# A change to a kernel

A Trainium2 kernel in raw Bass. Each change is traced through the code before it is run; then its result is given, and at the end why.

## The inputs

From the reference program:

~~~python
kernel_name = 'mk_conv_attn_hybrid_d2_conv_nchw1024_r4_f72ebf'
~~~

The reference program's inputs, by name, type and shape:

~~~text
x: float32 [16, 256, 16, 16]
L0_conv_cheb: float32 [3, 256, 256]
L0_conv_Theta: float32 [3, 16, 16]
L0_conv_W1: float32 [16]
L0_conv_W2: float32 [16, 16]
L0_conv_W3: float32 [16]
L0_conv_b_s: float32 [1, 256, 256]
L0_conv_V_s: float32 [256, 256]
L0_conv_U1: float32 [256]
L0_conv_U2: float32 [16, 256]
L0_conv_U3: float32 [16]
L0_conv_b_e: float32 [1, 16, 16]
L0_conv_V_e: float32 [16, 16]
L0_conv_tw: float32 [16, 16, 1, 3]
L0_conv_tb: float32 [16]
L0_conv_rw: float32 [16, 16]
L0_conv_rb: float32 [16]
L0_conv_gamma: float32 [16]
L0_conv_beta: float32 [16]
L1_attn_Wq: float32 [256, 256]
L1_attn_Wk: float32 [256, 256]
L1_attn_Wv: float32 [256, 256]
L1_attn_Wo: float32 [256, 256]
L1_attn_bo: float32 [256]
L1_ffn_router_w: float32 [16, 256]
L1_ffn_correction_bias: float32 [16]
L1_ffn_gate_w: float32 [16, 256, 64]
L1_ffn_up_w: float32 [16, 256, 64]
L1_ffn_down_w: float32 [16, 64, 256]
L1_ffn_shared_gate_w: float32 [512, 256]
L1_ffn_shared_up_w: float32 [512, 256]
L1_ffn_shared_down_w: float32 [256, 512]
~~~

## The kernel

This version passes the check below. Parts that the changes do not touch are left out, as marked.

~~~python
import concourse.bass as bass
from concourse import mybir
from collections import namedtuple
from contextlib import ExitStack
F32 = mybir.dt.float32
F32R = mybir.dt.float32r
I32 = mybir.dt.int32
ALU = mybir.AluOpType
ACT = mybir.ActivationFunctionType
AX = mybir.AxisListType
P = 128
B = 16
N = 256
T = 16
L = 256
# ... lines 16 to 34 left out
    at = 0
# ... lines 36 to 48 left out
    def of(self, pair):
        return self.early[pair] if pair < len(self.early) else self.sem
    def at(self, pair, name):
        before = pair - len(self.early) if pair >= len(self.early) else 0
        return before * len(self.names) + self.names.index(name) + 1
    def mark(self, pair, name):
        turn = self.turns.get(pair, 0)
        assert self.names[turn] == name, (name, self.names[turn])
        self.turns[pair] = turn + 1
        return self.of(pair), 1
# ... lines 59 to 139 left out
        orders = [[n for q, n in out if q == p and n in CHAINS[c]] for p in range(PAIRS)]
# ... lines 141 to 152 left out
GROUPS = [f"{b}{lc}" for b in range(2) for lc in range(2)]
NO_TILE = ["xg", "rd", "Eexp", "rv0", "rv1", "nrm", "nrm2", "at0", "at1", "exp", "silu"] + ["V" + g for g in GROUPS] + CHAINS["tail"] + CHAINS["ffn"] + [n for c in ONCE for n in CHAINS[c]] + "lg r1 r2 r3 r4 cb".split()
RING = 4
def banks_of(name):
# ... lines 157 to 163 stand in the diff
        def sb(name, shape, dt=F32):
            return ctx.enter_context(nc.sbuf_tensor(name, shape, dt))
        def sem(name):
            return ctx.enter_context(nc.semaphore(name))
        with ExitStack() as loading:
            raw = loading.enter_context(nc.sbuf_tensor("raw_weights", [P, 2 * 768 + 4 * FF + CHUNKS * N], F32))[:, :]
        wqkv_l = sb("wqkv_l", [P, 2, 768], F32R)
        gate_l = sb("gate_l", [P, 2, FF], F32R)
        up_l = sb("up_l", [P, 2, FF], F32R)
        down_l = sb("down_l", [P, CHUNKS, N], F32R)
# ... lines 174 to 185 stand in the diff
        carrier = sb("carrier", [1, 6])
        iw1 = sb("iw1", [T, 18])
        wqkv_h = sb("wqkv_h", [P, 2, 768], F32R)
        wo_s = sb("wo_s", [P, 2, N])
        router = sb("router", [P, 2, 2, 16], F32R)
# ... lines 191 to 197 stand in the diff
        sl = sb("sl", [P, 512])[:, :]
        hb = sb("hb", [P, 512])[:, :]
        def small_at(name, rows=P):
            a, b = SMALL[name]
            return sm[0:rows, a:b]
        def const_at(name, rows=P):
            a, b = CONST[name]
            return cs[0:rows, a:b]
        ident = const_at("ident")
        def views(whole):
            place = [0]
            def part(*shape):
# ... lines 210 to 219 left out
        def conv_room(first, filters, x_f, little, rows):
            part = views(first)
            xT = part(2, 2, N)
# ... lines 223 to 228 left out
            te, eT, eq = (part(2 * T)[0:T].rearrange("p (b s) -> p b s", b=2) for i in range(3))
# ... lines 230 to 233 left out
            emax, esum = part(2)[0:T], part(2)[0:T]
            part = views(rows)
            return Room(
# ... lines 237 to 239 left out
                y_s=[v.rearrange("p (m c k s) -> p m c k s", m=2, c=2, k=3) for v in (y_f, first[:, 1024:2560])],
# ... lines 241 to 290 left out
        bank = [ctx.enter_context(nc.psum_tensor(f"ring{i}", [P, 512], F32)) for i in range(RING)]
# ... lines 292 to 295 left out
        def tile(p, name):
            return bank[PLACE[p, name] % RING]
        def x1_at(p):
            return kept[:, p % 3]
# ... lines 300 to 305 left out
        load = {n: sem("load_" + n) for n in ("first", "small", "rest", "graph", "blocks")}
# ... lines 307 to 315 left out
        out_stored = [sem(f"out_stored{i}") for i in range(3)]
        prep_dve = sem("prep_dve")
        prep_act = sem("prep_act")
        prep_pool = sem("prep_pool")
# ... lines 320 to 323 left out
        def filled_at(p, name):
            sig = filled[chain_of(name)]
            return sig.of(p), sig.at(p, name)
        def fill(p, name):
# ... lines 328 to 334 stand in the diff
            "p2": "th0 th1", "sp0": "ex00 ex01", "sp1": "ex10 ex11", "rv0": "ns00 ns01", "rv1": "ns10 ns11",
            "o0": "sg0", "o1": "sg1", "tc0": "relu0", "tc1": "relu1"}), early("conv_by_act"))
        conv_pool = Signal(sem("conv_by_pool"), ["rstd"], early("conv_by_pool"))
        conv_pe = Signal(sem("conv_by_pe"), in_order("conv", {"o0": "o00 o01"}), early("conv_by_pe"))
# ... lines 339 to 344 left out
        attn_dve = Signal(sem("attn_by_dve"), in_order("attn", {
            "tok0": norm_names["0"], "tok1": norm_names["1"], "nrm": "shift", "xl0": "lo0", "xl1": "lo1", "k0": "kmin0 k0",
# ... lines 347 to 371 left out
        READ_OUT = {"gn": [(conv_dve, "gm")], "M": [(conv_dve, "um")], "prod": [(conv_dve, "te")],
                    "Epre": [(conv_dve, "esub")], "Erep": [(conv_dve, "WE")], "lr": [(conv_act, "r21")],
                    "kt": [(attn_act, "kt")], "kv": [(attn_dve, "kvm")], "dent": [(attn_dve, "da")]}
        for b in BI:
            READ_OUT["xT" + b] = [(conv_act, "xT" + b)]
            READ_OUT["p2_" + b] = [(conv_dve, "pb" + b)]
            READ_OUT["sp" + b] = [(conv_act, f"ex{b}1")]
            READ_OUT["st" + b] = [(conv_dve, f"A{b}2")]
            READ_OUT["o" + b] = [(conv_act, "sg" + b)]
            READ_OUT["tc" + b] = [(conv_act, "relu" + b)]
            READ_OUT["tok" + b] = [(attn_act, f"nm{2 * int(b) + 1}")]
            READ_OUT["tk" + b] = [(route_act, f"nm{2 * int(b) + 1}")]
            READ_OUT["xl" + b] = [(attn_dve, "lo" + b)]
            READ_OUT["xn" + b] = [(route_dve, "lo" + b)]
            READ_OUT["q" + b] = [(attn_dve, "q" + b)]
            READ_OUT["k" + b] = [(attn_dve, "k" + b)]
# ... lines 388 to 394 stand in the diff
        def wait_fill(eng, i):
            turn, name = FILLS[i]
            for signal, result in READ_OUT[name]:
# ... lines 398 to 431 left out
        for half in (1, 0):
            feed_forward(gateT, gate_h, gate_l, 2 * wide, 0, half)
        EARLY_PIECES = len(PIECES)
        for half in (1, 0):
            feed_forward(gateT, gate_h, gate_l, 2 * wide, 1, half)
            for k in range(2):
                feed_forward(upT, up_h, up_l, 6 * wide, k, half)
        for k in (2, 3, 0, 1):
            third = slice(3 * k, 3 * k + 3)
            PIECES.append((down[3 * k * P:(3 * k + 3) * P, :].rearrange("(c j) n -> j c n", j=P), down_h[:, third, :], down_l[:, third, :],
                           raw[:, wide * (10 + k):wide * (11 + k)].rearrange("p (c n) -> p c n", c=3)))
# ... lines 443 to 449 stand in the diff
        def _(sp):
            for b in range(2):
                sp.dma_start(rooms[0].x_s[:, b], x_v[0, b]).then_inc(early_x_loaded[0], 16)
            sp.dma_start(cs[:, 0:256], consts[:, 0:256]).then_inc(load["first"], 16)
            sp.dma_start(sm[:, :], small).then_inc(load["small"], 16)
            sp.dma_start(cs[:, 256:], consts[:, 256:]).then_inc(load["rest"], 16)
            for b in range(2):
                sp.dma_start(rooms[1].x_s[:, b], x_v[1, b]).then_inc(early_x_loaded[1], 16)
# ... lines 458 to 464 stand in the diff
            for k in range(3):
                sp.dma_start(cheb_s[:, k], cheb[k].rearrange("(c m) n -> m c n", m=P)).then_inc(load["graph"], 16)
            sp.dma_start(wo_s[:, :, :], woT.rearrange("(c j) k -> j c k", j=P)).then_inc(load["graph"], 16)
            for i in range(len(PIECES)):
                if i == EARLY_PIECES:
                    sp.wait_ge(tail_dve.of(1), tail_dve.at(1, "n30"))
                    sp.wait_ge(tail_pool.of(1), tail_pool.at(1, "n31"))
                sp.dma_start(PIECES[i][3], PIECES[i][0]).then_inc(piece_loaded[i], 16)
            def prefetch(p):
                sp.wait_ge(tail_pool.of(p - 1), tail_pool.at(p - 1, "xb1"))
                for b in range(2):
                    sp.dma_start(rooms[ROOMS - 1].x_s[:, b], x_v[p, b]).then_inc(x_loaded, 16)
            def store(p, b):
                done = second_half if b else ffn_dve
                sp.wait_ge(done.of(p), done.at(p, f"out{b}"))
                sp.dma_start(out_v[p, b], x1_at(p)[:, :, b, :]).then_inc(out_stored[p % 3], 16)
            def keep_rows(p):
                sp.wait_ge(route_act.of(p), route_act.at(p, "cb"))
                sp.dma_start(rows_kept[p % 2], comb[:, :]).then_inc(rows_written, 16)
                sp.wait_ge(rows_written, 16 * (p + 1))
            def spread_denominators(p):
                sp.wait_ge(attn_dve.of(p), attn_dve.at(p, "dr"))
                by_head = dens_kept[p % 2]
                sp.dma_start(by_head.rearrange("h (q l) -> q h l", l=P), rdh).then_inc(dens_written, 16)
                sp.wait_ge(dens_written, 16 * (p + 1))
                for c in range(2):
                    sp.dma_start(rd_s[:, c, :], by_head[8 * c:8 * c + 8].unsqueeze(1).to_broadcast([8, 16, 512])).then_inc(dens_spread, 16)
            def spread_rows(p, r):
                j = ROUTED_STEPS[r]
                if p or r > 1:
                    user = (p, ROUTED_STEPS[r - 2]) if r > 1 else (p - 1, ROUTED_STEPS[r - 2])
                    sp.wait_ge(ffn_dve.of(user[0]), ffn_dve.at(user[0], f"w{user[1]}"))
                first = 2 * chunks_of(j)[0]
                toks = slice(j // HALF * L, (j // HALF + 1) * L)
                for e in range(2):
                    source = rows_kept[p % 2].rearrange("(c e) l -> e c l", e=2)[e, first // 2:first // 2 + 2, toks]
                    sp.dma_start(over[64 * e:64 * e + 64, r % 2].rearrange("p (c l) -> p c l", c=2),
                                 source.unsqueeze(0).to_broadcast([64, 2, L])).then_inc(over_loaded[r % 2], 16)
# ... lines 503 to 515 left out
            for i in range(3):
                sp.wait_ge(out_stored[i], 32 * len(range(i, PAIRS, 3)))
        @block.gpsimd
        def _(pool):
            pool.memset(minus_half[:, :], -0.5).then_inc(prep_pool, 1)
# ... lines 521 to 527 stand in the diff
            pool.memset(etake[:, :, :], FILLER).then_inc(prep_pool, 1)
            pool.memset(v_s[:, :, :, :, :], 0.0).then_inc(prep_pool, 1)
            pool.wait_ge(prep_pool, 1)
            def front(p, name):
                g = room(p)
                if name == "gn":
                    pool.wait_ge(conv_dve.of(p), conv_dve.at(p, "gvar"))
                    pool.tensor_tensor(g.grstd[:, :], g.gvar[:, :], minus_half[:, 0:4], ALU.pow).then_inc(*conv_pool.mark(p, "rstd"))
                if name == "xb":
                    if p == 0:
                        pool.wait_ge(load["small"], 16)
                    pool.wait_ge(conv_dve.of(p), conv_dve.at(p, "xg3"))
                    beta = small_at("beta").unsqueeze(1).to_broadcast([P, 2, T]).unsqueeze(2).to_broadcast([P, 2, T, T])
                    for b in range(2):
                        pool.wait_ge(*filled_at(p, f"o{b}"))
                        pool.tensor_tensor(g.xb[b].rearrange("p (m f t) -> p m f t", m=2, t=T), g.x_s[:, b].rearrange("p m (f t) -> p m f t", t=T),
                                           beta, ALU.add).then_inc(*tail_pool.mark(p, f"xb{b}"))
                if name == "z1":
                    gm = small_at("gamma").unsqueeze(1).to_broadcast([P, 2, T]).unsqueeze(2).to_broadcast([P, 2, T, T])
                    for b in range(2):
                        pool.wait_ge(tail_dve.of(p), tail_dve.at(p, f"sub{b}"))
                        pool.wait_ge(tail_act.of(p), tail_act.at(p, f"sq{b}"))
                        pool.tensor_tensor(rows_of(p, b), rows_of(p, b), gm, ALU.mult).then_inc(*tail_pool.mark(p, f"zg{b}"))
                if name == "z3":
                    pool.wait_ge(tail_dve.of(p), tail_dve.at(p, f"y{NEWTON - 1}"))
                    pool.wait_ge(tail_pool.of(p), tail_pool.at(p, "zg1"))
                    pool.tensor_tensor(rows_of(p, 1), rows_of(p, 1), per_row(g.vrstd[:, 1]), ALU.mult).then_inc(*tail_pool.mark(p, "n11"))
                    pool.wait_ge(tail_pool.of(p), tail_pool.at(p, "n11"))
                    pool.wait_ge(tail_pool.of(p), tail_pool.at(p, "xb1"))
                    pool.tensor_tensor(rows_of(p, 1), rows_of(p, 1), g.xb[1].rearrange("p (m o t) -> p m o t", m=2, t=T), ALU.add).then_inc(*tail_pool.mark(p, "n31"))
# ... lines 558 to 563 left out
            def ffn(p, kind, j):
                if kind == "w":
                    pool.wait_ge(ffn_act.of(p), ffn_act.at(p, f"hi{j}"))
                    pool.tensor_tensor(hl[:, j % 2, :], hb, hh[:, j % 2, :].bitcast(F32), ALU.subtract).then_inc(*ffn_pool.mark(p, f"lo{j}"))
            run((pool, front, lambda p, name: None, ffn))
        @block.scalar
        def _(act):
            act.wait_ge(load["small"], 16)
            act.activation(router[:, :, 0, :], small_at("router").rearrange("p (k e) -> p k e", k=2), ACT.Copy).then_inc(prep_act, 1)
            def split(i):
                act.wait_ge(piece_loaded[i], 16)
                act.activation(PIECES[i][1], PIECES[i][3], ACT.Copy).then_inc(piece_high, 1)
            def heads(ps, c):
                return ps.rearrange("p (lc j e) -> p (lc j) e", lc=2, e=32)[:, :, 16 * c:16 * c + 16]
            def front(p, name):
                if name in CHAINS["high"]:
                    split(int(name[4:]))
                    return
# ... lines 582 to 595 stand in the diff
                if name in ("Y0", "Y1"):
                    b = int(name[1])
                    if b == 0 and p >= ROOMS:
# ... lines 599 to 606 stand in the diff
                if name == "Epre":
                    act.wait_ge(conv_dve.of(p), conv_dve.at(p, "esub"))
                    act.activation(g.eT[:, :, :], g.eT[:, :, :], ACT.Tanh, scale=0.125).then_inc(*conv_act.mark(p, "expE"))
                if name == "lr":
                    act.activation(g.l2, t[:, 0:N], ACT.Copy).then_inc(*conv_act.mark(p, "l2"))
                    for b in range(2):
                        act.activation(g.r2[64 * b:64 * b + T, :], t[64 * b + 32:64 * b + 32 + T, 0:N], ACT.Copy).then_inc(*conv_act.mark(p, f"r2{b}"))
                if name == "p2":
                    for b in range(2):
                        act.wait_ge(conv_dve.of(p), conv_dve.at(p, f"pb{b}"))
                        act.activation(g.th[:, b], g.th[:, b], ACT.Tanh, scale=0.5).then_inc(*conv_act.mark(p, f"th{b}"))
                if name in ("sp0", "sp1"):
                    b = int(name[2])
                    act.wait_ge(conv_dve.of(p), conv_dve.at(p, f"smax{b}"))
                    for kc in range(2):
                        act.activation(g.sT[:, b, kc, :], t[:, kc * N:(kc + 1) * N], ACT.Exp, bias=g.smax[:, b, kc:kc + 1],
                                       accum_out=g.ssum[:, b, kc:kc + 1]).then_inc(*conv_act.mark(p, f"ex{b}{kc}"))
                if name in ("rv0", "rv1"):
                    b = int(name[2])
                    act.wait_ge(conv_dve.of(p), conv_dve.at(p, f"rinv{b}"))
                    for kc in range(2):
                        act.activation(g.sT[:, b, kc, :], g.sT[:, b, kc, :], ACT.Copy, scale=g.rinv[:, b, kc:kc + 1]).then_inc(*conv_act.mark(p, f"ns{b}{kc}"))
                if name in ("o0", "o1"):
                    b = int(name[1])
# ... lines 631 to 638 stand in the diff
                if name == "silu":
                    act.activation(carrier[:, 4 + p % 2:5 + p % 2], carrier[:, 1:2], ACT.Silu)
                if name == "z1":
                    for b in range(2):
                        act.wait_ge(tail_dve.of(p), tail_dve.at(p, f"sub{b}"))
                        act.activation(g.zsq[:, b].rearrange("p (m r) -> p m r", m=2), x1_at(p)[:, :, b, :], ACT.Square).then_inc(*tail_act.mark(p, f"sq{b}"))
                if name in ("nrm", "nrm2"):
                    sig, own_sig, tiles = (attn_dve, attn_act, ["tok0", "tok1"]) if name == "nrm" else (route_dve, route_act, ["tk0", "tk1"])
                    act.wait_ge(sig.of(p), sig.at(p, "shift"))
                    for q in range(4):
                        act.activation(xt[:, q // 2, q % 2, :], tile(p, tiles[q // 2])[:, (q % 2) * N:(q % 2 + 1) * N], ACT.Identity,
                                       bias=shift[:, q:q + 1], scale=trs[:, q:q + 1]).then_inc(*own_sig.mark(p, f"nm{q}"))
                if name in ("xl0", "xl1"):
                    c = int(name[2])
                    act.activation(normed_h[p % 2][:, c, :], t[:, :], ACT.Copy).then_inc(*attn_act.mark(p, f"hi{c}"))
# ... lines 654 to 657 left out
                if name == "q1":
                    for c in range(2):
                        act.wait_ge(attn_dve.of(p), attn_dve.at(p, f"q{c}"))
                        act.activation(q_eo[:, 0, c, :], q_f[:, c, :], ACT.Copy, scale=const_at("even")).then_inc(*attn_act.mark(p, f"qe{c}"))
                        act.activation(q_eo[:, 1, c, :], q_f[:, c, :], ACT.Copy, scale=const_at("odd")).then_inc(*attn_act.mark(p, f"qo{c}"))
                if name in ("v0", "v1"):
                    b = int(name[1])
                    act.activation(v_s[:, b].rearrange("p c j e -> p (c j) e")[:, :, 0:16], heads(t[:, :], 0), ACT.Copy).then_inc(*attn_act.mark(p, f"ve{b}"))
                    act.activation(v_s[:, b].rearrange("p c j e -> p (c j) e")[:, :, 32:48], heads(t[:, :], 1), ACT.Copy).then_inc(*attn_act.mark(p, f"vo{b}"))
                if name == "kt":
                    act.activation(ktok[:, :], t[:, :], ACT.Copy).then_inc(*attn_act.mark(p, "kt"))
                if name in ("xn0", "xn1"):
                    c = int(name[2])
                    act.activation(normed_h[p % 2][:, c, :], t[:, :], ACT.Copy).then_inc(*route_act.mark(p, f"hi{c}"))
            def route(p, name):
# ... lines 673 to 678 left out
                if name == "cb":
                    if p:
                        act.wait_ge(rows_written, 16 * p)
                    act.activation(comb[:, :], t[0:EXPERTS, :], ACT.Copy).then_inc(*route_act.mark(p, "cb"))
            def ffn(p, kind, j):
# ... lines 684 to 688 left out
                if kind == "w":
                    act.wait_ge(ffn_dve.of(p), ffn_dve.at(p, f"w{j}" if routed(j) else f"h{j}"))
                    act.activation(hh[:, j % 2, :], hb, ACT.Copy).then_inc(*ffn_act.mark(p, f"hi{j}"))
            run((act, front, route, ffn))
        @block.vector
        def _(dve):
            def prepare():
                dve.wait_ge(load["small"], 16)
                dve.wait_ge(load["first"], 16)
                dve.tensor_scalar(ve_h[:, :, :], small_at("ve", T).unsqueeze(1).to_broadcast([T, 4, T]), 0.5, None, ALU.mult).then_inc(prep_dve, 1)
                dve.tensor_copy(iw1[:, 0:16], const_at("ident", T)[:, 0:16]).then_inc(prep_dve, 1)
                dve.tensor_copy(iw1[:, 16:17], small_at("w1", T)).then_inc(prep_dve, 1)
# ... lines 701 to 708 stand in the diff
                dve.tensor_tensor(low, whole, high.bitcast(F32), ALU.subtract).then_inc(piece_low, 1)
            def layer_stats(p, sig, t, b):
                for lc in range(2):
                    q = 2 * b + lc
                    dve.bn_stats(tst[:, q, :], t[:, lc * N:(lc + 1) * N]).then_inc(*sig.mark(p, f"bs{q}"))
            def gather_stats(p, sig):
# ... lines 715 to 719 left out
                dve.tensor_scalar(tve[:, :], tmv[:, :, 1], 1e-5, None, ALU.add).then_inc(*sig.mark(p, "ve"))
            def norm_shift(p, sig, pool_sig):
                dve.wait_ge(pool_sig.of(p), pool_sig.at(p, "rstd"))
                dve.scalar_tensor_tensor(shift[:, :], tmv[:, :, 0], -1.0, trs[:, :], ALU.mult, ALU.mult).then_inc(*sig.mark(p, "shift"))
            def own(sig, p, name):
                dve.wait_ge(sig.of(p), sig.at(p, name))
            def front(p, name):
# ... lines 727 to 732 left out
                if name in ("M", "prod", "Epre", "Erep", "sp0", "sp1", "tok0", "tok1", "xl0", "xl1",
                            "k0", "k1", "q0", "q1", "kv", "dent", "wo0", "wo1", "tk0", "tk1", "xn0", "xn1"):
                    dve.wait_ge(*filled_at(p, name))
# ... lines 736 to 766 left out
                    dve.tensor_reduce(g.ab[:, 0, 0:T], g.um.rearrange("p (s f) -> p s f", f=T), AX.X, ALU.add).then_inc(*cv.mark(p, "sums"))
# ... lines 768 to 770 left out
                if name == "prod":
                    dve.tensor_tensor(g.te[:, :, :], t[0:T, 0:32].rearrange("p (b s) -> p b s", b=2),
                                      small_at("be", T).unsqueeze(1).to_broadcast([T, 2, T]), ALU.add).then_inc(*cv.mark(p, "te"))
                if name == "Epre":
                    e = t[0:T, 0:32].rearrange("p (b s) -> p b s", b=2)
                    dve.tensor_reduce(g.emax[:, :], e, AX.X, ALU.max).then_inc(*cv.mark(p, "emax"))
                    own(cv, p, "emax")
                    dve.tensor_tensor(g.eT[:, :, :], e, g.emax[:, :].unsqueeze(2).to_broadcast([T, 2, T]), ALU.subtract).then_inc(*cv.mark(p, "esub"))
                if name == "Eexp":
                    dve.wait_ge(conv_act.of(p), conv_act.at(p, "expE"))
                    dve.tensor_scalar(g.eq[:, :, :], g.eT[:, :, :], -1.0, 1.0, ALU.mult, ALU.add).then_inc(*cv.mark(p, "e1"))
                    own(cv, p, "e1")
                    dve.reciprocal(g.eq[:, :, :], g.eq[:, :, :]).then_inc(*cv.mark(p, "e2"))
                    own(cv, p, "e2")
                    dve.scalar_tensor_tensor(g.eT[:, :, :], g.eT[:, :, :], 1.0, g.eq[:, :, :], ALU.add, ALU.mult).then_inc(*cv.mark(p, "e3"))
                    own(cv, p, "e3")
                    dve.tensor_tensor(g.eT[:, :, :], g.eT[:, :, :], g.eT[:, :, :], ALU.mult).then_inc(*cv.mark(p, "e4"))
                    own(cv, p, "e4")
                    dve.tensor_tensor(g.eT[:, :, :], g.eT[:, :, :], g.eT[:, :, :], ALU.mult).then_inc(*cv.mark(p, "e5"))
                    own(cv, p, "e5")
                    dve.tensor_reduce(g.esum[:, :], g.eT[:, :, :], AX.X, ALU.add).then_inc(*cv.mark(p, "esum"))
                    own(cv, p, "esum")
                    dve.reciprocal(g.emax[:, :], g.esum[:, :]).then_inc(*cv.mark(p, "erec"))
                    own(cv, p, "erec")
                    dve.tensor_tensor(g.eTx, g.eT[:, :, :].unsqueeze(3).to_broadcast([T, 2, T, T]),
                                      g.emax[:, :].unsqueeze(2).to_broadcast([T, 2, T]).unsqueeze(3).to_broadcast([T, 2, T, T]), ALU.mult).then_inc(*cv.mark(p, "ET"))
                if name == "Erep":
                    if p == 0:
                        dve.wait_ge(prep_pool, PREP_POOL)
                    e = t[:, 0:128].rearrange("p (q s) -> p q s", q=4)
                    dve.tensor_scalar(g.ab[:, :, 32:48], e[:, :, 0:16], small_at("w3"), None, ALU.mult).then_inc(*cv.mark(p, "EW"))
# ... lines 802 to 810 stand in the diff
                    dve.wait_ge(*filled_at(p, name))
# ... lines 812 to 817 stand in the diff
                if name in ("rv0", "rv1"):
                    b = int(name[2])
                    dve.wait_ge(conv_act.of(p), conv_act.at(p, f"ex{b}1"))
                    dve.reciprocal(g.rinv[:, b, :], g.ssum[:, b, :]).then_inc(*cv.mark(p, f"rinv{b}"))
                if name in ("st0", "st1"):
                    b = int(name[2])
                    dve.wait_ge(*filled_at(p, name))
# ... lines 825 to 827 left out
                    for k in range(3):
                        if b and k < 2:
                            dve.wait_ge(conv_pe.of(p), conv_pe.at(p, f"o0{k}"))
                        if b and k == 2:
                            dve.wait_ge(*filled_at(p, "o0"))
                        dve.tensor_tensor(g.a_s[:, k].rearrange("p c n -> p (c n)"), t[:, :], cheb_s[:, k].rearrange("p c n -> p (c n)"), ALU.mult).then_inc(*cv.mark(p, f"A{b}{k}"))
                if name == "z1":
                    for b in range(2):
                        dve.wait_ge(conv_act.of(p), conv_act.at(p, f"relu{b}"))
                        dve.tensor_reduce(g.msum[:, b].rearrange("p (m o) -> p m o", m=2), rows_of(p, b), AX.X, ALU.add).then_inc(*tl.mark(p, f"sum{b}"))
                    for b in range(2):
                        own(tl, p, f"sum{b}")
                        dve.scalar_tensor_tensor(rows_of(p, b), per_row(g.msum[:, b]), -1.0 / T, rows_of(p, b), ALU.mult, ALU.add).then_inc(*tl.mark(p, f"sub{b}"))
                if name == "z2":
                    for b in range(2):
                        dve.wait_ge(tail_act.of(p), tail_act.at(p, f"sq{b}"))
                        dve.tensor_reduce(g.vsum[:, b].rearrange("p (m o) -> p m o", m=2), g.zsq[:, b].rearrange("p (m o t) -> p m o t", m=2, t=T),
                                          AX.X, ALU.add).then_inc(*tl.mark(p, f"vs{b}"))
# ... lines 846 to 961 left out
                dve.tensor_tensor(pairs[:, :, 3:5], g[:, :, 0:2], g[:, :, 2:4], ALU.add).then_inc(*rt.mark(p, "p2"))
# ... lines 963 to 1003 left out
            def ffn(p, kind, j):
# ... lines 1005 to 1015 left out
                if kind == "out":
# ... lines 1017 to 1021 left out
                    dve.tensor_tensor(kept_half, d_ps[:, :].rearrange("p (m l) -> p m l", m=2), kept_half, ALU.add).then_inc(*(second_half if j else ffn_dve).mark(p, f"out{j}"))
            run((dve, front, route, ffn))
        @block.tensor
        def _(pe):
            pe.wait_ge(load["first"], 16)
# ... lines 1027 to 1030 left out
            def scores(p, name):
                b, lc = map(int, name[1:])
                cols = slice(b * L + lc * P, b * L + lc * P + P)
                for n in banks_of(name):
                    wait_bank(pe, p, n)
                for c in range(2):
                    for j, n in enumerate(banks_of(name)):
                        rows = slice(32 * j, 32 * j + 32)
                        last = pe.matmul(tile(p, n)[:, 2 * c * P:(2 * c + 2) * P], k_f[rows, c, cols], q_eo[rows, :, c, cols],
                                         start=True, stop=True, tile_position=(32 * j, 0))
                last.then_inc(*fill(p, name))
            def filter_products(p, name):
                g = room(p)
                b = int(name[1])
                for n in banks_of(name):
                    wait_bank(pe, p, n)
                for m in range(2):
                    for c in range(2):
# ... lines 1049 to 1055 stand in the diff
                b, lc = map(int, name[1:])
                pe.wait_ge(attn_dve.of(p), attn_dve.at(p, f"S{name[1:]}_3"))
                if (b, lc) == (0, 0) and p:
                    pe.wait_ge(route_act.of(p - 1), route_act.at(p - 1, "cb"))
                for c in range(2):
                    for odd in range(2):
                        for j in range(4):
                            rows = slice(32 * j, 32 * j + 32)
                            last = pe.matmul(num[rows, c * L + lc * P:c * L + lc * P + P], v_s[:, b, lc, 4 * c + j, 16 * odd:16 * odd + 32],
                                             p_s[:, j, (2 * c + odd) * P:(2 * c + odd + 1) * P], start=(lc == 0 and c == 0 and odd == 0),
                                             stop=(odd == 1), skip_group_check=True, tile_position=(0, 32 * j))
                last.then_inc(*pv_done.mark(p, name))
            def front(p, name):
# ... lines 1069 to 1075 left out
                if name == "gn":
                    pe.wait_ge(conv_dve.of(p), conv_dve.at(p, "m2"))
                    pe.matmul(t[:, 0:8], const_at("mean8"), g.mv[:, :, :].rearrange("p q s -> p (q s)"), start=True, stop=True).then_inc(*fill(p, name))
                if name in ("xT0", "xT1"):
                    b = int(name[2])
                    for c in range(2):
                        for m in range(2):
                            if c == 0:
                                pe.wait_ge(conv_dve.of(p), conv_dve.at(p, f"xg{2 * b + m}"))
                            last = pe.transpose(t[:, c * N + m * P:c * N + (m + 1) * P], g.xg[:, b, m, c * P:(c + 1) * P], ident)
                    last.then_inc(*fill(p, name))
                if name == "M":
                    if p == 0:
                        pe.wait_ge(load["small"], 16)
                    pe.wait_ge(conv_dve.of(p), conv_dve.at(p, "xg3"))
                    sides = small_at("sides").rearrange("p (m q f) -> p m q f", m=2, q=2)
                    for m in range(2):
                        for b in range(2):
                            for side in range(2):
                                q = 2 * b + side
                                last = pe.matmul(t[32 * q:32 * q + 32, 0:256], sides[:, m, side], g.xg[:, b, m, :], start=(m == 0), stop=(m == 1),
                                                 skip_group_check=True, tile_position=(0, 32 * q))
# ... lines 1098 to 1104 stand in the diff
                    pe.wait_ge(conv_dve.of(p), conv_dve.at(p, "left1"))
                    for b in range(2):
                        last = pe.matmul(t[0:T, b * T:(b + 1) * T], g.ab[0:T, 2 * b, 0:T], g.ab[0:T, 2 * b + 1, 0:T], start=True, stop=True)
                    last.then_inc(*fill(p, name))
                if name == "Epre":
                    if p == 0:
                        pe.wait_ge(prep_dve, 6)
                    pe.wait_ge(conv_act.of(p), conv_act.at(p, "thE"))
                    pe.matmul(t[0:4 * T, 0:32], ve_h[:, :, :].rearrange("p r s -> p (r s)"), g.te[:, :, :].rearrange("p b s -> p (b s)"), start=True, stop=True).then_inc(*fill(p, name))
                if name == "Erep":
                    pe.wait_ge(conv_dve.of(p), conv_dve.at(p, "ET"))
# ... lines 1116 to 1120 left out
                if name == "lr":
                    pe.wait_ge(conv_dve.of(p), conv_dve.at(p, "WE"))
                    for c in range(2):
                        for b in range(2):
                            last = pe.matmul(t[64 * b:64 * b + 64, 0:N], g.ab[:, 2 * b + c, :], g.xT[:, b, c, :], start=(c == 0), stop=(c == 1),
                                             skip_group_check=True, tile_position=(0, 64 * b))
                    last.then_inc(*fill(p, name))
                if name == "p2":
                    pe.wait_ge(conv_act.of(p), conv_act.at(p, "r21"))
                    for n in banks_of(name):
                        wait_bank(pe, p, n)
                    for m in range(2):
                        for b in range(2):
                            rows = slice(64 * b, 64 * b + T)
                            last = pe.matmul(tile(p, f"p2_{b}")[:, m * N:(m + 1) * N], g.r2[rows, m * P:(m + 1) * P], g.l2[rows, :], start=True, stop=True,
                                             tile_position=(64 * b, 0))
                    last.then_inc(*fill(p, name))
# ... lines 1138 to 1144 stand in the diff
                            last = pe.matmul(t[:, kc * N:(kc + 1) * N], vs_s[:, jc, kc * P:(kc + 1) * P], g.th[:, b, jc, :], start=(jc == 0), stop=(jc == 1))
                    last.then_inc(*fill(p, name))
                if name in ("st0", "st1"):
                    b = int(name[2])
                    pe.wait_ge(conv_act.of(p), conv_act.at(p, f"ns{b}1"))
                    for kc in range(2):
                        for ic in range(2):
                            last = pe.transpose(t[:, ic * N + kc * P:ic * N + (kc + 1) * P], g.sT[:, b, kc, ic * P:(ic + 1) * P], ident)
                    last.then_inc(*fill(p, name))
                if name in ("o0", "o1"):
                    b = int(name[1])
                    pe.wait_ge(conv_act.of(p), conv_act.at(p, f"y{b}3"))
                    for k in range(3):
                        pe.wait_ge(conv_dve.of(p), conv_dve.at(p, f"A{b}{k}"))
                        for m in range(2):
                            for c in range(2):
                                last = pe.matmul(t[:, c * N:(c + 1) * N], g.y_s[b][:, m, c, k], g.a_s[:, k, m, :],
                                                 start=(k == 0 and m == 0 and c == 0), stop=(k == 2 and m == 1), skip_group_check=True)
                        if b == 0 and k < 2:
                            last.then_inc(*conv_pe.mark(p, f"o0{k}"))
# ... lines 1165 to 1182 stand in the diff
                    b = int(name[-1])
                    if name[1] == "o":
                        done = tail_pool if b else tail_dve
                        pe.wait_ge(done.of(p), done.at(p, f"n3{b}"))
                    else:
                        pe.wait_ge(attn_dve.of(p), attn_dve.at(p, "x21"))
                    for lc in range(2):
                        for c in range(2):
                            last = pe.transpose(t[:, lc * N + c * P:lc * N + (c + 1) * P], x1_at(p)[:, c, b, lc * P:(lc + 1) * P], ident)
                    last.then_inc(*fill(p, name))
                if name in ("xl0", "xl1", "xn0", "xn1"):
# ... lines 1194 to 1206 left out
                if name in ("v0", "v1"):
# ... lines 1208 to 1211 left out
                    for lc in range(2):
                        cols = slice(b * L + lc * P, b * L + (lc + 1) * P)
# ... lines 1214 to 1257 left out
            def route(p, name):
                t = num
                if name == "lg":
                    pe.wait_ge(route_dve.of(p), route_dve.at(p, "lo1"))
                    for q in range(4):
                        cols = slice(q * P, (q + 1) * P)
# ... lines 1264 to 1272 left out
            def ffn(p, kind, j):
                toks = slice(j // HALF * L, (j // HALF + 1) * L)
                pair = chunks_of(j)
                if kind == "gu":
# ... lines 1277 to 1290 left out
                    for t, wh, wl, result in zip(gate_up(p, j), (gate_h, up_h), (gate_l, up_l), "gu"):
                        for x, chunk in enumerate(pair):
                            cols = slice(chunk * P, (chunk + 1) * P)
# ... lines 1294 to 1296 left out
                if kind in ("dn", "dn_last"):
# ... lines 1298 to 1304 left out
                    for x, chunk in enumerate(pair):
                        part = slice(x * L, (x + 1) * L)
                        for m in range(2):
                            rows = slice(m * P, (m + 1) * P)
# ... lines 1309 to 1312 left out
def kernel(**inputs):
# ... lines 1314 to 1319 left out
    def rows(v):
# ... lines 1321 to 1335 left out
    small = _np.concatenate([
        sides, weigh_sides, by_tf(a["L0_conv_W3"][:, None]),
        by_tf(a["L0_conv_W2"]), short(a["L0_conv_W1"][:, None]), short(a["L0_conv_V_e"].T), short(a["L0_conv_b_e"][0].T),
        rows(a["L0_conv_tb"][None]), rows(a["L0_conv_rb"][None]), rows(a["L0_conv_gamma"][None]), rows(a["L0_conv_beta"][None]),
        a["L1_attn_bo"].reshape(2, P).T, a["L1_ffn_router_w"].T.reshape(2, P, 16).transpose(1, 0, 2).reshape(P, 32),
        rows(a["L1_ffn_correction_bias"][None])], axis=1)
    p = _np.arange(P)
    c = {
        "ident": p[:, None] == p[None], "mean8": (p[:, None] // 8 == p[None] // 8) / 8.0,
        "heads16": p[:, None] // 16 == p[None] // 16, "causal": p[:, None] <= p[None],
        "even": (p[:, None] // 16) % 2 == 0, "odd": (p[:, None] // 16) % 2 == 1,
# ... lines 1347 to 1362 stand in the diff
        "upT": _np.concatenate([a["L1_ffn_up_w"].transpose(1, 0, 2).reshape(256, -1), a["L1_ffn_shared_up_w"].T], axis=1),
        "down": _np.concatenate([a["L1_ffn_down_w"].reshape(-1, 256), a["L1_ffn_shared_down_w"].T], axis=0),
    }
    nc = _bacc.Bacc("TRN2", target_bir_lowering=False, num_devices=1, dynamic_dma_scratch_size=4096)
    arrays, args = {}, {}
    for name, v in given.items():
        v = _np.ascontiguousarray(v)
        arrays[f"in_{name}"] = v
        args[name] = nc.dram_tensor(f"in_{name}", v.shape, _mybir.dt.from_np(v.dtype), kind="ExternalInput").ap()
    args["out"] = nc.dram_tensor("out_x", a["x"].shape, F32, kind="ExternalOutput").ap()
    graph_attention_moe(nc, **args)
    r = _run(nc, [arrays], core_ids=[0])
    return r.results[0]["out_x"]
~~~

## The check

Each version is built for the chip and then run in the instruction-level simulator with its race detector on. The run must end, and the outputs must be finite and agree with the reference within bounds. A version can fail by a data race, a semaphore race, a deadlock, NaN or inf, wrong values, a read of memory that it has not written, or a refusal by the build. The simulator fills memory that was never written with NaN and refuses most reads of bytes that still belong to an earlier tile.

## Change 1, to the kernel above

~~~diff
--- before.py
+++ after.py
@@ -157,7 +157,7 @@
     return [f"{name}_{j}" for j in range({"S": 4, "Y": 4, "p2": 2}.get(name if name == "p2" else "" if name == "rd" else name[0], 0))] or [name]
 FILLS = [(p, t) for p, n in PROGRAM if n not in NO_TILE for t in banks_of(n)]
 PLACE = {f: i for i, f in enumerate(FILLS)}
-def graph_attention_moe(nc, x, out, small, consts, cheb, theta, residual, tconv, vsT, bsT, wqkvT, woT, gateT, upT, down):
+def graph_attention_moe(nc, x, out, small, consts, cheb, theta, tconv, vsT, bsT, wqkvT, woT, gateT, upT, down):
     x_v = x.rearrange("(p b) (c n) f t -> p b n c (f t)", b=2, n=P)
     out_v = out.rearrange("(p b) (c n) f t -> p b n c (f t)", b=2, n=P)
     with ExitStack() as ctx:
@@ -174,12 +174,9 @@
         sm = sb("small_parameters", [P, N_SMALL])
         cs = sb("constants", [P, N_CONST])
         cheb_s = sb("cheb_s", [P, 3, 2, N])
-        theta_s = sb("theta_s", [P, 3, 2, T])
-        residual_s = sb("residual_s", [P, T, 8])
+        theta_s = sb("theta_s", [P, 4, 2, T])
         tconv_s = sb("tconv_s", [P, T, 10])
-        bias = sb("bias", [P, T])
-        bias_h = sb("bias_h", [P, T], F32R)
-        bias_hl = sb("bias_hl", [P, T], F32R)
+        bias = sb("bias", [P, 2, T])
         vs_s = sb("vs_s", [P, 2, N])
         bs_s = sb("bs_s", [P, 2, N])
         ve_h = sb("ve_h", [T, 4, T])
@@ -191,7 +188,6 @@
         gate_h = sb("gate_h", [P, 2, FF], F32R)
         up_h = sb("up_h", [P, 2, FF], F32R)
         down_h = sb("down_h", [P, CHUNKS, N], F32R)
-        ones = sb("ones", [P, P], F32R)
         over = sb("weights_over_hidden", [P, 2, 512])
         rdh = sb("one_over_denominator", [P, P])[:, :]
         kept = sb("kept", [P, 3, 2, 2, L])
@@ -328,7 +324,7 @@
             return filled[chain_of(name)].mark(p, name)
         conv_dve = Signal(sem("conv_by_dve"), in_order("conv", {
             "gn": "bn0 bn1 bn2 bn3 ag0 ag1 ag2 ag3 msq m2 gm gsq gvar", "xg": "xg0 xg1 xg2 xg3",
-            "M": "um sums left0 right1 left1", "prod": "te", "Epre": "emax esub", "Eexp": "e1 e2 e3 e4 e5 esum erec ET", "Erep": "EW WE", "p2": "pb0 pb1",
+            "M": "um sums left0 right1 left1", "prod": "te", "Epre": "emax esub", "Eexp": "e1 e2 e3 e4 e5 esum erec ET", "Erep": "EW WE", "p2": "pb0 pb1", "Y0": "r00 r01 r02 r03", "Y1": "r10 r11 r12 r13", "tc0": "res0", "tc1": "res1",
             "sp0": "smax0", "sp1": "smax1", "rv0": "rinv0", "rv1": "rinv1", "st0": "A00 A01 A02", "st1": "A10 A11 A12"}), early("conv_by_dve"))
         conv_act = Signal(sem("conv_by_act"), in_order("conv", {
             "xT0": "xT0", "xT1": "xT1", "Y0": "y00 y01 y02 y03", "Y1": "y10 y11 y12 y13", "prod": "thE", "Epre": "expE", "lr": "l2 r20 r21",
@@ -388,7 +384,7 @@
             READ_OUT["v" + b] = [(attn_act, "vo" + b)]
             READ_OUT["wo" + b] = [(attn_dve, "x2" + b)]
             for j in range(4):
-                READ_OUT[f"Y{b}_{j}"] = [(conv_act, f"y{b}{j}")]
+                READ_OUT[f"Y{b}_{j}"] = [(conv_act, f"y{b}{j}"), (conv_dve, f"r{b}{j}")]
         for g in GROUPS:
             for n in banks_of("S" + g):
                 READ_OUT[n] = [(attn_dve, n)]
@@ -443,7 +439,7 @@
         ONE_PART = 3 + 5
         BOTH_PARTS = 3 + 8
         ROUTED_DOWN = {2: 13, 3: 14, 4: 14, 5: 14}
-        PREP_POOL = 11
+        PREP_POOL = 10
         assert len(PIECES) == len(CHAINS["high"]) == len(CHAINS["low"])
         block = ctx.enter_context(nc.Block())
         @block.sync
@@ -458,7 +454,6 @@
             for b in range(2):
                 sp.dma_start(rooms[2].x_s[:, b], x_v[2, b]).then_inc(x_loaded, 16)
             sp.dma_start(theta_s[:, :, :, :], theta).then_inc(load["blocks"], 16)
-            sp.dma_start(residual_s[:, :, :], residual).then_inc(load["blocks"], 16)
             sp.dma_start(tconv_s[:, :, :], tconv).then_inc(load["blocks"], 16)
             sp.dma_start(vs_s[:, :, :], vsT.rearrange("(c j) k -> j c k", j=P)).then_inc(load["graph"], 16)
             sp.dma_start(bs_s[:, :, :], bsT.rearrange("(c j) k -> j c k", j=P)).then_inc(load["graph"], 16)
@@ -521,7 +516,6 @@
             pool.memset(carrier[:, 1:2], 0.0).then_inc(prep_pool, 1)
             for r in rooms:
                 pool.memset(r.ab[:, :, :], 0.0).then_inc(prep_pool, 1)
-            pool.memset(bias_hl[:, :].bitcast(F32), 0.0).then_inc(prep_pool, 1)
             pool.memset(gs[:, :, :], FILLER).then_inc(prep_pool, 1)
             pool.memset(gtake[:, :, :], FILLER).then_inc(prep_pool, 1)
             pool.memset(es[:, :, :], FILLER).then_inc(prep_pool, 1)
@@ -582,14 +576,11 @@
                 g = room(p)
                 t = tile(p, name) if (p, name) in PLACE else None
                 if t is not None:
-                    act_reads = name in ("xT0", "xT1", "lr", "o0", "o1", "tc0", "tc1", "xl0", "xl1", "xn0", "xn1", "kt", "q0", "q1", "k0", "k1", "v0", "v1")
+                    act_reads = name in ("xT0", "xT1", "lr", "o0", "o1", "xl0", "xl1", "xn0", "xn1", "kt", "q0", "q1", "k0", "k1", "v0", "v1")
                     if act_reads:
                         act.wait_ge(*filled_at(p, name))
                 if name == "M" and p == 0:
-                    act.wait_ge(prep_dve, 6)
-                    act.wait_ge(prep_pool, 6)
-                    act.activation(bias_h[:, :], bias[:, :], ACT.Copy).then_inc(prep_act, 1)
-                    act.activation(bias_hl[64:65, :], bias[64:65, :], ACT.Copy).then_inc(prep_act, 1)
+                    act.wait_ge(prep_pool, 2)
                 if name in ("xT0", "xT1"):
                     b = int(name[2])
                     act.activation(g.xT[:, b].rearrange("p c n -> p (c n)"), t[:, :], ACT.Copy).then_inc(*conv_act.mark(p, name))
@@ -599,8 +590,8 @@
                         act.wait_ge(tail_dve.of(p - 1), tail_dve.at(p - 1, "n30"))
                     act.wait_ge(*filled_at(p, name))
                     for j, n in enumerate(banks_of(name)):
-                        act.activation(g.y_s[b].rearrange("p m c k s -> p (m c k) s")[:, :, 32 * j:32 * j + 32],
-                                       tile(p, n)[:, 0:384].rearrange("p (q s) -> p q s", s=32), ACT.Copy).then_inc(*conv_act.mark(p, f"y{b}{j}"))
+                        act.activation(g.y_s[b].rearrange("p m c k s -> p (m c) k s")[:, :, :, 32 * j:32 * j + 32],
+                                       tile(p, n)[:, :].rearrange("p (q k s) -> p q k s", k=4, s=32)[:, :, 0:3, :], ACT.Copy).then_inc(*conv_act.mark(p, f"y{b}{j}"))
                 if name == "prod":
                     act.wait_ge(conv_dve.of(p), conv_dve.at(p, "te"))
                     act.activation(g.te[:, :, :], g.te[:, :, :], ACT.Tanh, scale=0.5).then_inc(*conv_act.mark(p, "thE"))
@@ -631,8 +622,7 @@
                     act.activation(g.sg[:, b].rearrange("p c n -> p (c n)"), t[:, :], ACT.Relu).then_inc(*conv_act.mark(p, f"sg{b}"))
                 if name in ("tc0", "tc1"):
                     b = int(name[2])
-                    if p >= 3:
-                        act.wait_ge(out_stored[p % 3], 32 * (p // 3))
+                    act.wait_ge(conv_dve.of(p), conv_dve.at(p, f"res{b}"))
                     act.activation(x1_at(p)[:, :, b, :], t[:, :].rearrange("p (m r) -> p m r", m=2), ACT.Relu).then_inc(*conv_act.mark(p, f"relu{b}"))
                 if name == "exp":
                     act.activation(carrier[:, 2 + p % 2:3 + p % 2], carrier[:, 1:2], ACT.Exp)
@@ -701,8 +691,8 @@
                 dve.tensor_copy(iw1[:, 17:18], small_at("w1", T)).then_inc(prep_dve, 1)
                 dve.wait_ge(prep_act, 1)
                 dve.tensor_tensor(router[:, :, 1, :], small_at("router").rearrange("p (k e) -> p k e", k=2), router[:, :, 0, :].bitcast(F32), ALU.subtract).then_inc(prep_dve, 1)
-                dve.tensor_tensor(bias[:, :], small_at("tb"), small_at("rb"), ALU.add).then_inc(prep_dve, 1)
-                dve.tensor_scalar(ones[:, :], ident, 0.0, 1.0, ALU.mult, ALU.add).then_inc(prep_dve, 1)
+                dve.tensor_tensor(bias[:, :, :], small_at("tb").unsqueeze(1).to_broadcast([P, 2, T]), small_at("rb").unsqueeze(1).to_broadcast([P, 2, T]),
+                                  ALU.add).then_inc(prep_dve, 1)
             def split(i):
                 _, high, low, whole = PIECES[i]
                 dve.wait_ge(piece_high, i + 1)
@@ -802,9 +792,6 @@
                     dve.tensor_tensor(g.ab[:, :, 0:16], small_at("w2").unsqueeze(1).to_broadcast([P, 4, T]), e[:, :, 16:17].to_broadcast([P, 4, T]), ALU.mult).then_inc(*cv.mark(p, "WE"))
                 if name == "lr" and p == 0:
                     dve.wait_ge(load["rest"], 16)
-                    dve.wait_ge(prep_act, 3)
-                    dve.wait_ge(prep_dve, 6)
-                    dve.tensor_tensor(bias_hl[96:97, :], bias[96:97, :], bias_h[96:97, :].bitcast(F32), ALU.subtract).then_inc(prep_dve, 1)
                     dve.wait_ge(load["graph"], 96)
                     dve.tensor_scalar(vs_s[:, :, :], vs_s[:, :, :], 0.5, None, ALU.mult).then_inc(prep_dve, 1)
                 if name == "p2":
@@ -812,6 +799,24 @@
                     for b in range(2):
                         dve.tensor_tensor(g.th[:, b].rearrange("p c n -> p (c n)"), tile(p, f"p2_{b}")[:, :], bs_s[:, :, :].rearrange("p c n -> p (c n)"),
                                           ALU.add).then_inc(*cv.mark(p, f"pb{b}"))
+                if name in ("Y0", "Y1"):
+                    b = int(name[1])
+                    dve.wait_ge(*filled_at(p, name))
+                    if p == 0 and not b:
+                        dve.wait_ge(prep_dve, 6)
+                    if p >= 3:
+                        dve.wait_ge(out_stored[p % 3], 32 * (p // 3))
+                    for j, n in enumerate(banks_of(name)):
+                        by_k = tile(p, n)[:, :].rearrange("p (m c k s) -> p m c k s", m=2, c=2, k=4)
+                        dve.tensor_tensor(x1_at(p)[:, :, b, :].rearrange("p m (c s) -> p m c s", c=2)[:, :, :, 32 * j:32 * j + 32], by_k[:, :, :, 3, :],
+                                          bias[:, :, :].rearrange("p t o -> p (t o)").unsqueeze(1).to_broadcast([P, 2, 2 * T]).unsqueeze(1).to_broadcast([P, 2, 2, 2 * T]),
+                                          ALU.add).then_inc(*cv.mark(p, f"r{b}{j}"))
+                if name in ("tc0", "tc1"):
+                    b = int(name[2])
+                    dve.wait_ge(*filled_at(p, name))
+                    own(cv, p, f"r{b}3")
+                    by_o = t[:, :].rearrange("p (m o t) -> p m o t", m=2, t=T)
+                    dve.tensor_tensor(by_o, by_o, x1_at(p)[:, :, b, :].rearrange("p m (t o) -> p m o t", o=T), ALU.add).then_inc(*cv.mark(p, f"res{b}"))
                 if name in ("sp0", "sp1"):
                     b = int(name[2])
                     dve.tensor_reduce(g.smax[:, b, :], t[:, :].rearrange("p (c n) -> p c n", c=2), AX.X, ALU.max, negate=True).then_inc(*cv.mark(p, f"smax{b}"))
@@ -1049,7 +1054,7 @@
                         q = 2 * m + c
                         for j, n in enumerate(banks_of(name)):
                             rows = slice(32 * j, 32 * j + 32)
-                            last = pe.matmul(tile(p, n)[:, q * 96:(q + 1) * 96], g.xT[rows, b, c, m * P:(m + 1) * P],
+                            last = pe.matmul(tile(p, n)[:, q * P:(q + 1) * P], g.xT[rows, b, c, m * P:(m + 1) * P],
                                              theta_s[rows, :, :, :].rearrange("p k t o -> p (k t o)"), start=True, stop=True, tile_position=(32 * j, 0))
                 last.then_inc(*fill(p, name))
             def weigh(p, name):
@@ -1098,7 +1103,7 @@
                     last.then_inc(*fill(p, name))
                 if name in ("Y0", "Y1"):
                     if p == 0:
-                        pe.wait_ge(load["blocks"], 48)
+                        pe.wait_ge(load["blocks"], 32)
                     pe.wait_ge(conv_act.of(p), conv_act.at(p, f"xT{name[1]}"))
                     filter_products(p, name)
                 if name == "prod":
@@ -1138,7 +1143,7 @@
                 if name in ("sp0", "sp1"):
                     b = int(name[2])
                     if p == 0:
-                        pe.wait_ge(prep_dve, 9)
+                        pe.wait_ge(prep_dve, 7)
                     pe.wait_ge(conv_act.of(p), conv_act.at(p, f"th{b}"))
                     for kc in range(2):
                         for jc in range(2):
@@ -1165,18 +1170,11 @@
                     last.then_inc(*fill(p, name))
                 if name in ("tc0", "tc1"):
                     b = int(name[2])
-                    if p == 0:
-                        pe.wait_ge(prep_dve, 8)
-                        pe.wait_ge(prep_pool, 6)
                     pe.wait_ge(conv_act.of(p), conv_act.at(p, f"sg{b}"))
                     by_o = t[:, :].rearrange("p (m o t) -> p m o t", m=2, t=T)
-                    pe.matmul(by_o, ones[:, :], bias_hl[:, :].unsqueeze(1).to_broadcast([P, 2, T]).unsqueeze(3).to_broadcast([P, 2, T, T]),
-                              start=True, stop=False, skip_group_check=True)
                     for m in range(2):
                         cols = slice(m * P, (m + 1) * P)
-                        for c in range(2):
-                            pe.matmul(by_o[:, m, :, 8 * c:8 * c + 8], g.xT[:, b, c, cols], residual_s[:, :, :], start=False, stop=False, skip_group_check=True)
-                        pe.matmul(by_o[:, m, :, 0:9], g.sg[:, b, 0, cols], tconv_s[:, :, 1:10], start=False, stop=False, skip_group_check=True)
+                        pe.matmul(by_o[:, m, :, 0:9], g.sg[:, b, 0, cols], tconv_s[:, :, 1:10], start=(m == 0), stop=False, skip_group_check=True)
                         last = pe.matmul(by_o[:, m, :, 7:16], g.sg[:, b, 1, cols], tconv_s[:, :, 0:9], start=False, stop=True, skip_group_check=True)
                     last.then_inc(*fill(p, name))
                 if name in ("tok0", "tok1", "tk0", "tk1"):
@@ -1347,16 +1345,15 @@
         "heads": _np.concatenate([p[:, None] // 16 + 8 * h == _np.arange(32)[None] for h in range(2)], axis=1),
     }
     consts = _np.concatenate([c[n].astype(f32) for n in CONST], axis=1)
-    theta = _np.zeros((8, T, 3, 2, T), f32)
-    residual = _np.zeros((8, T, T, 8), f32)
+    theta = _np.zeros((8, T, 4, 2, T), f32)
     tconv = _np.zeros((8, T, T, 10), f32)
     for t in range(8):
-        theta[t, :, :, t % 2, :] = a["L0_conv_Theta"].transpose(1, 0, 2)
-        residual[t, :, :, t] = a["L0_conv_rw"].T
+        theta[t, :, 0:3, t % 2, :] = a["L0_conv_Theta"].transpose(1, 0, 2)
+        theta[t, :, 3, t % 2, :] = a["L0_conv_rw"].T
         tconv[t, :, :, t:t + 3] = a["L0_conv_tw"][:, :, 0, ::-1].transpose(1, 0, 2)
-    theta, residual, tconv = (v.reshape((P,) + v.shape[2:]) for v in (theta, residual, tconv))
+    theta, tconv = (v.reshape((P,) + v.shape[2:]) for v in (theta, tconv))
     given = {
-        "x": a["x"], "small": small, "consts": consts, "cheb": a["L0_conv_cheb"], "theta": theta, "residual": residual, "tconv": tconv,
+        "x": a["x"], "small": small, "consts": consts, "cheb": a["L0_conv_cheb"], "theta": theta, "tconv": tconv,
         "vsT": a["L0_conv_V_s"].T, "bsT": a["L0_conv_b_s"][0].T,
         "wqkvT": _np.concatenate([a["L1_attn_Wq"].T, a["L1_attn_Wk"].T, a["L1_attn_Wv"].T], axis=1), "woT": a["L1_attn_Wo"].T,
         "gateT": _np.concatenate([a["L1_ffn_gate_w"].transpose(1, 0, 2).reshape(256, -1), a["L1_ffn_shared_gate_w"].T], axis=1),
~~~

### Trace

1. Hunks in order.
- Signature: drops `residual`.
- SBUF: `theta_s` grows to [P,4,2,T]; `residual_s`, `bias_h`, `bias_hl` go; `bias` becomes [P,2,T].
- `ones` goes.
- `conv_dve` gains marks `r00..r13`, `res0`, `res1`.
- `READ_OUT` of each `Y{b}_{j}` bank gains `(conv_dve, r{b}{j})`.
- `PREP_POOL` 11 to 10.
- SP: one `load["blocks"]` DMA fewer.
- Pool: one memset fewer.
- ACT: no fill wait for tc; at "M" only `prep_pool >= 2`; two `prep_act` increments go.
- ACT Y copy: new output and input access patterns.
- ACT tc: `out_stored` wait replaced by `res{b}`.
- DVE prepare: broadcast `bias`; `ones` goes.
- DVE "lr": two waits and one increment go.
- DVE: new Y block (reads Y banks, writes `kept`) and tc block (PSUM in place).
- PE Y matmul: 128 columns per q.
- PE waits: `blocks` 32, `prep_dve` 7.
- PE tc: bias and residual matmuls go, `start=(m == 0)`.
- Host: `theta` gains slot k=3.

2. Counts. `load["blocks"]`: `theta_s` and `tconv_s` give 2×16 = 32, the full count. `prep_dve` in `prepare`: `ve_h`, three `iw1` copies, `router`, `bias` give 6; the `vs_s` scaling gives 7, which "sp" waits for. The old total was 7+1+1 = 9, agreeing with the old constant. `prep_pool`: `minus_half` 1, `carrier` 2, three rooms 3 to 5, six more memsets give 11 before (with `bias_hl` at 6) by the constant and 10 now. The printed lines give `gs`, `gtake`, `es`, `etake`, `v_s`: five after the old 6, so 11 before and 10 now. ACT's wait for 2 covers `carrier`. `prep_act` now ends at 1 and the printed wait for 3 is removed. These counts agree.

3. Removed waits. PE tc lost `prep_dve >= 8` and `prep_pool >= 6`, which guarded `ones` and `bias_hl`, both gone. ACT's fill wait for tc is replaced by `res{b}`, and the DVE instruction that marks it follows `filled_at(p, name)`. The `out_stored` wait moved to the DVE Y block, now the first printed writer of `kept[:, p % 3]`: p=3 waits 32 on slot 0, p=6 waits 64. Whether this earlier wait can close a cycle depends on `PROGRAM` and the store order, which are left out.

4. PE Y matmul. The moving operand `theta_s[rows]` is 4·2·16 = 128 wide, and q = 0..3 writes columns 0:128 to 384:512, exactly one bank per row tile j. Column layout is (m c k s) with k=4, s=32. In bounds.

5. ACT Y copy, output operand. The line is `g.y_s[b].rearrange("p m c k s -> p (m c k) s")[:, :, :, 32 * j:32 * j + 32]`. The printed room line builds `y_s` as `"p (m c k s) -> p m c k s", m=2, c=2, k=3` over 1536 columns, so s = 128. The rearrange target has three axes: [128, 12, 128]. The diff left that pattern unchanged and added a fourth index. Does a three-axis view take four indices? The first three `:` consume p, (m c k) and s, and the slice `32*j:32*j+32` has no axis left. The input is `"p (q k s) -> p q k s"` cut to [128, 4, 3, 32], which matches a four-axis output "(m c) k s", not the written one. Even with the surplus index ignored, the output would hold 1536 elements per partition against 384 in the input. This expression is evaluated while the ACT stream is built, at p=0, "Y0", j=0, before any instruction runs. The operand cannot be formed, so the build stops here.

6. Y banks, two readers. ACT waits `filled_at(p, name)` and reads banks j=0..3. The new DVE block waits on the same fill and reads the same banks j=0..3, all 128 partitions, at columns k=3. No wait on `y{b}{j}` stands in the DVE block, and none on `r{b}{j}` in the ACT block. The Trainium skill, "PSUM — Partial Sum Buffer", states that a ScalarE read and a VectorE read of one bank and quadrant collide even at disjoint columns. This is a PSUM bank conflict, reachable only in a run.

7. DVE Y operands. Output: `x1_at(p)[:, :, b, :]` as [P, m, c, 128] cut to 32, so [P,2,2,32]. The PSUM input `by_k[:, :, :, 3, :]` is [P,2,2,32], the only PSUM input. `bias` flattens to 32 and broadcasts to the same shape. `bias` is written in `prepare` and `prep_dve >= 6` precedes the first read. Column c·128 + 32j + 16(t%2) + o equals 16·t + o with t = 8c + 2j + t%2, which the tc block reads back as "(t o) -> o t". Rows 32j..32j+31 hold t = 2j and 2j+1, matching `theta[t, :, 3, t % 2, :]`. The layout is consistent.

8. PE tc accumulation. m=0: the first matmul has `start=True`, clearing the bank's written-bits and writing t=0:9; the second writes t=7:16, adding at 7 and 8 and overwriting at 9 to 15 where the bits are clear. m=1: bits are still clear, so t=0:9 overwrites and the second matmul behaves alike. All 512 columns are written. The same skill page states that a matmul without the first flag overwrites where the bit is clear, which closes this.

9. DVE tc. `tensor_tensor(by_o, by_o, x1...)` has one PSUM input, one SBUF input and an fp32 PSUM write. It follows the fill and `own(cv, p, f"r{b}3")`. ACT's Relu overwrites the same `kept` half only after `res{b}`, and `READ_OUT["tc" + b]` on `relu{b}` comes later still, so the bank is released after both accesses. Ordered.

10. Mark order. `mark` asserts the turn order; the Y block marks r{b}0..3 and the tc block `res{b}`, as the new names list them. `in_order` is left out. Space: `theta_s` gains 128 bytes while `residual_s` and `ones` free 1024, so no sum is needed.

11. Weighing. Step 5 is met on every schedule and before simulation: a four-index subscript on a three-axis view, with element counts that also disagree. The bank conflict of step 6 is second, since it needs a built kernel. The forecast is a refusal by the build at the ACT Y copy.

Verdict before the run: the build refuses it (chance of passing: 2 in 100).

### Result

The version failed with a data race.

~~~text
PsumBankConflict: PSUM bank conflict (core 0): DVE READ(ring2) and the earlier Activation READ(ring2) both use PSUM bank 2, partitions 0-31, and nothing orders them: the earlier instruction is Activation instruction #6 and engine DVE is only synchronized with Activation instructions through #4.
Prior Instruction I-793 : ACT Activation wait:S[conv_tile_filled_of_pair0]>=5 out=[dt.float32@shared_set+4608:[[7680, 128], [128, 12], [1, 32]]] in=[dt.float32@ring2_set:[[512, 128], [128, 4], [1, 96]], 0, 1, 0] func=ActivationFunctionType.Copy  update:S[conv_by_act_of_pair0]++1
Current Instruction I-2060 : DVE TensorTensor wait:S[prep_dve]>=6 out=[dt.float32@kept_set:[[3072, 128], [512, 2], [128, 2], [1, 32]]] in=[dt.float32@ring2_set+96:[[512, 128], [128, 4], [1, 32]], dt.float32@bias_set:[[32, 128], [0, 2], [0, 2], [1, 32]]] op=AluOpType.add  update:S[conv_by_dve_of_pair0]++1
~~~

## Trying a fix

Step 6 found this fault. The message's ring2 is a `Y0` bank: Activation I-793 copies its first 96 columns per q into `y_s`, and DVE I-2060 reads column 96 onward into `kept`. Only the fill orders both; DVE knows Activation through #4, not #6.

~~~diff
--- before.py
+++ after.py
@@ -591,4 +591,5 @@
                     act.wait_ge(*filled_at(p, name))
                     for j, n in enumerate(banks_of(name)):
+                        act.wait_ge(conv_dve.of(p), conv_dve.at(p, f"r{b}{j}"))
                         act.activation(g.y_s[b].rearrange("p m c k s -> p (m c) k s")[:, :, :, 32 * j:32 * j + 32],
                                        tile(p, n)[:, :].rearrange("p (q k s) -> p q k s", k=4, s=32)[:, :, 0:3, :], ACT.Copy).then_inc(*conv_act.mark(p, f"y{b}{j}"))
~~~

Each ACT copy now follows the DVE read of its bank, for both b and all four j; `READ_OUT` already holds the refill for both. No count or space changes. DVE's Y block waits for no ACT copy, so ACT's `n30` wait closes no direct cycle. The earlier `out_stored` wait now also holds ACT, and the left-out program order could make that a deadlock. A hidden hazard on `kept` is possible; a pass is more likely. Chance of passing: 77 in 100.

The patched version passed the check.

The run confirms that the `r{b}{j}` wait closes the conflict and that no deadlock follows in the simulator, `out_stored` included; the patched version was not run on a chip. This is a cure: every Y bank now has ordered readers, and the whole change stays. From p=3 it also holds ACT's copies behind `out_stored`. A wait on `y{b}{j}` in the DVE Y block would order the same two reads; whether it can close a cycle with ACT's wait for `n30` rests on left-out lines.

## Why change 1 failed

The deciding rule is in the Trainium skill, "PSUM — Partial Sum Buffer": two engines on one bank and quadrant at once collide, read against read included. The same page gives status 1004 and wrong data for colliding readers, so a chip would be harmed whenever the two reads overlap in time. Before the change ScalarE was the only reader of a Y bank, and `READ_OUT` released the bank through `y{b}{j}`.

The trace in hindsight. Step 6 found the real fault, but step 11 ranked it second behind step 5, which went wrong: "The operand cannot be formed, so the build stops here." In the new line the pattern `"p m c k s -> p (m c) k s"` has four axes, but that step counts the axes of the removed pattern `"p (m c k) s"`. It is false that the diff left the pattern unchanged, that the target is [128, 12, 128] and that the counts disagree: the four indices fit, and output and input are both [128, 4, 3, 32]. Step 11 repeats the error as "a four-index subscript on a three-axis view". The message shows the operand built as `[[7680, 128], [128, 12], [1, 32]]`: 12 × 32 = 384 elements, matching the input's 4 × 96 = 384. The 12 is the four (m c) rows times the three k rows, which lie at one step of 128, and the slice is on s. The patched version leaves this line alone, so it is no fault. Step 6 rested on printed waits and a skill page and should have decided the forecast.

To carry over. When a change gives a PSUM bank a second reading engine, check that wherever the two touch the same quadrant one starts only after the other has completed, by a direct wait or through another engine, since a shared wait on the fill and disjoint columns do not separate them. Before forecasting that an indexing expression is refused, count the axes in the pattern of the added line, not of the removed one.
